# A change to a kernel

A Trainium2 kernel in Tile for eight cores. Each change is traced through the code before it is run; then its result is given, and at the end why.

## The inputs

From the reference program:

~~~python
kernel_name = 'mk_decoder_preln_d1_seqx_r8_6a9439'
~~~

The reference program's inputs, by name, type and shape, before any split over the cores:

~~~text
x: bfloat16 [4, 256, 128]
ctx_1024: bfloat16 [4, 64, 128]
L0_attn_w_qkv: bfloat16 [128, 384]
L0_attn_ln_w: bfloat16 [128]
L0_attn_w_proj: bfloat16 [128, 128]
L0_xattn_ln_gamma: bfloat16 [128]
L0_xattn_ln_beta: bfloat16 [128]
L0_xattn_w_q: bfloat16 [128, 1024]
L0_xattn_w_kv: bfloat16 [128, 2048]
L0_xattn_w_out: bfloat16 [1024, 128]
L0_xattn_b_out: bfloat16 [128]
L0_xattn_gate: bfloat16 [1]
L0_ffn_router_w: bfloat16 [16, 128]
L0_ffn_bias: bfloat16 [16]
L0_ffn_gate_w: bfloat16 [16, 128, 128]
L0_ffn_up_w: bfloat16 [16, 128, 128]
L0_ffn_down_w: bfloat16 [16, 128, 128]
L0_ffn_sh_gate_w: bfloat16 [128, 256]
L0_ffn_sh_up_w: bfloat16 [128, 256]
L0_ffn_sh_down_w: bfloat16 [256, 128]
~~~

## The kernel

This version passes the check below.

~~~python
import ml_dtypes
import numpy as np
import concourse.bass as bass
import concourse.tile as tile
from concourse import mybir
from concourse.libnrt import PhysicalAddress, get_dma_mask_from_physical, logical_to_physical_core_id
DP = ("core_a", "core_b", "hbm")
F32 = mybir.dt.float32
F32R = mybir.dt.float32r
F16 = mybir.dt.float16
BF = mybir.dt.bfloat16
I32 = mybir.dt.int32
ALU = mybir.AluOpType
ACT = mybir.ActivationFunctionType
AX = mybir.AxisListType
def input_shard_spec():
    return {
        "x": (("core_a", "core_b"), "hbm", None),
        "ctx_1024": (("core_a", "core_b"), None, None),
    }
def _mask(src, dst):
    return get_dma_mask_from_physical(src, dst)
def _consts():
    p = np.arange(128)
    mask_t = np.where((p[:, None] % 32) > np.arange(32)[None, :], -1e30, 0.0)
    mask_s = np.where(np.arange(32)[None, :] > (p[:, None] % 32), -1e30, 0.0)
    ones_bd = (p[:, None] // 32 == (np.arange(128)[None, :] // 8) % 4).astype(np.float64)
    blk2 = (p[:, None] // 64 == np.arange(2)[None, :]).astype(np.float64)
    c = np.concatenate([mask_t, mask_s, ones_bd, blk2], axis=1)
    return np.ascontiguousarray(c.astype(ml_dtypes.bfloat16))
def kernel(tc: tile.TileContext, ins: dict, outs: list) -> None:
    nc = tc.nc
    sp = nc.sync
    P = 128
    cst = nc.inline_tensor(_consts(), name="kconsts")
    low = nc.inline_tensor(
        np.ascontiguousarray(np.broadcast_to(np.r_[-2.0 - np.arange(16) * 2.0**-19, 3e38], (128, 17)).astype(np.float32)), name="klow"
    )
    with tc.sbuf_pool(name="sb", bufs=1) as sb, tc.psum_pool(name="ps", bufs=1) as ps:
        def st(shape, dt, name):
            return sb.tile(list(shape), dt, name=name)
        def bank(i, shape, dt, name):
            return ps.tile(list(shape), dt, name=name, tag="b%d" % i)
        mine = st([P, 128], BF, "mine")
        every = st([P, 8, 128], BF, "every")
        ET = mybir.EngineType
        nc.gpsimd.memset(every[:], 0.0)
        with tc.manual_schedule(engines={ET.PE, ET.DVE, ET.Activation, ET.Pool, ET.SP}):
            _body(tc, nc, ins, st, bank, cst, low, mine)
        with tc.collective(replica_groups=[list(range(8))], shared_outs=[every[:]], sems=1) as cc:
            (recv,) = cc.sems
            for arm in tc.SwitchCoreId([ET.Pool], n=128):
                node = arm.logical - arm.logical % 8
                r = arm.logical % 8
                src = arm.pa
                masks = {}
                for k in range(8):
                    masks[k] = _mask(logical_to_physical_core_id(node + k, arm.node_id_4), logical_to_physical_core_id(node, arm.node_id_4))
                dst = PhysicalAddress.from_phys(logical_to_physical_core_id(node, arm.node_id_4), node_id=arm.node_id_4)
                cc.remote_dma(
                    every[:, r, :],
                    mine[:],
                    remote_sem=recv,
                    pid=dst.pnc,
                    routing_id=dst.rid,
                    dma_engine_mask=masks[r],
                )
                if r == 0:
                    cc.wait_inc(recv, sum(bin(m).count("1") for m in masks.values()), acquire=[every[:]])
        sp.dma_start(out=outs[0][:, :, :].flatten_outer_dims().rearrange("(r p) f -> p r f", p=128), in_=every[:])
def _body(tc, nc, ins, st, bank, cst, low, mine):
    P = 128
    pe, act, dve, pool, sp = nc.tensor, nc.scalar, nc.vector, nc.gpsimd, nc.sync
    x_sb = st([P, 128], BF, "x_sb")
    wqkv = st([P, 384], BF, "wqkv")
    ctx = st([64, 128], BF, "ctx")
    cs_t = st([P, 194], BF, "cs_t")
    lnw = st([P, 128], BF, "lnw")
    wkv = st([P, 2048], BF, "wkv")
    wq2 = st([P, 1024], BF, "wq2")
    wp = st([P, 128], BF, "wp")
    wo2 = st([P, 8, 128], BF, "wo2")
    gb = st([P, 2], BF, "gb")
    gate = st([P, 1], BF, "gate")
    bo = st([P, 1], BF, "bo")
    rw = st([16, 128], BF, "rw")
    rbias = st([P, 16], BF, "rbias")
    masked = st([P, 17], F32, "masked")
    gw = st([P, 18, 128], BF, "gw")
    uw = st([P, 18, 128], BF, "uw")
    dw = st([P, 18, 128], BF, "dw")
    sp.dma_start(out=x_sb[:], in_=ins["x"][:, :, :].flatten_outer_dims())
    act.dma_start(out=wqkv[:], in_=ins["L0_attn_w_qkv"][:, :])
    sp.dma_start(out=ctx[:], in_=ins["ctx_1024"][:, :, :].flatten_outer_dims())
    act.dma_start(out=lnw[:], in_=ins["L0_attn_ln_w"][:].unsqueeze(0).broadcast_to([P, 128]))
    sp.dma_start(out=cs_t[:], in_=cst[:, :])
    sp.dma_start(out=wkv[:], in_=ins["L0_xattn_w_kv"][:, :])
    sp.dma_start(out=wq2[:], in_=ins["L0_xattn_w_q"][:, :])
    sp.dma_start(out=wp[:], in_=ins["L0_attn_w_proj"][:, :])
    sp.dma_start(out=wo2[:], in_=ins["L0_xattn_w_out"][:, :].rearrange("(j p) n -> p j n", p=128))
    sp.dma_start(out=gw[:, 16:18, :], in_=ins["L0_ffn_sh_gate_w"][:, :].rearrange("d (s f) -> d s f", s=2))
    sp.dma_start(out=uw[:, 16:18, :], in_=ins["L0_ffn_sh_up_w"][:, :].rearrange("d (s f) -> d s f", s=2))
    sp.dma_start(out=gw[:, 0:16, :], in_=ins["L0_ffn_gate_w"][:, :, :].rearrange("e d f -> d e f"))
    sp.dma_start(out=uw[:, 0:16, :], in_=ins["L0_ffn_up_w"][:, :, :].rearrange("e d f -> d e f"))
    sp.dma_start(out=dw[:, 16:18, :], in_=ins["L0_ffn_sh_down_w"][:, :].rearrange("(s f) d -> f s d", s=2))
    sp.dma_start(out=dw[:, 0:16, :], in_=ins["L0_ffn_down_w"][:, :, :].rearrange("e f d -> f e d"))
    ident_t = st([P, 128], BF, "ident")
    id16_t = st([P, 128], F16, "id16")
    onesf = st([P, 128], BF, "onesf")
    kh = st([P, 4, 136], F16, "kh")
    kl = st([P, 4, 136], F16, "kl")
    vh = st([P, 128], F16, "vh")
    sel = st([P, 4, 4, 32], F16, "sel")
    qh = st([P, 4, 160], F16, "qh")
    ql = st([P, 4, 160], F16, "ql")
    dve.memset(onesf[:], 1.0)
    pool.affine_select(
        out=ident_t[:], in_=onesf[:], pattern=[[-1, 128]], compare_op=ALU.is_equal, fill=0.0, base=0, channel_multiplier=1
    )
    pool.tensor_copy(id16_t[:], ident_t[:])
    ident, id16, ones = ident_t[:], id16_t[:], onesf[:]
    c5 = st([P, 4], F32, "c5")
    dve.memset(c5[:, 1:2], 1e-10)
    dve.memset(c5[:, 2:3], -0.5)
    for t in (kh, qh, kl, ql):
        dve.memset(t[:].rearrange("p a x -> p (a x)").bitcast(F32), 0.0)
    dve.tensor_copy(sel[:], id16_t[:].rearrange("p (g k) -> p g k", k=32).unsqueeze(2).broadcast_to([P, 4, 4, 32]))
    pool.dma_start(out=rw[:], in_=ins["L0_ffn_router_w"][:, :])
    pool.dma_start(out=gate[:], in_=ins["L0_xattn_gate"][:].unsqueeze(0).broadcast_to([P, 1]))
    pool.dma_start(out=gb[:, 0:1], in_=ins["L0_xattn_ln_gamma"][:].unsqueeze(1))
    pool.dma_start(out=gb[:, 1:2], in_=ins["L0_xattn_ln_beta"][:].unsqueeze(1))
    w2 = st([P, 128], F32, "w2")
    pool.tensor_tensor(out=w2[:], in0=lnw[:], in1=lnw[:], op=ALU.mult)
    pool.dma_start(out=rbias[:], in_=ins["L0_ffn_bias"][:].unsqueeze(0).broadcast_to([P, 16]))
    mask_t = cs_t[:, 0:32]
    mask_s = cs_t[:, 32:64]
    ones_bd = cs_t[:, 64:192]
    blk2 = cs_t[:, 192:194]
    act.preload_act_table_set("natural_log_exp_and_others")
    def kview(t):
        return t[:, :, 0:128].rearrange("p a (r e) -> p a r e", e=32)[:, :, :, 0:8]
    def qview(t):
        return t[:, :, 0:32]
    def kflat(t, a):
        return t[:].rearrange("p a x -> p (a x)")[:, a * 128:(a + 1) * 128]
    fill_rhs = ones.unsqueeze(1).broadcast_to([P, 2, 128])
    wcount = [0]
    def warm(n, b, m=128):
        t = bank(b, [P, 256], F32, "warm%d" % wcount[0])
        wcount[0] += 1
        for k in range(n):
            pe.matmul(t[0:m, :], ones[:, 0:m], fill_rhs, start=True, stop=True)
    warm(8, 7)
    xT_ps = bank(0, [P, 128], BF, "xT_ps")
    pe.transpose(xT_ps[:], x_sb[:], ident)
    xT = st([P, 128], BF, "xT")
    dve.tensor_copy(xT[:], xT_ps[:])
    warm(1, 7)
    cs_ps, csb, qkv = {}, {}, {}
    for c, o, cb, qb in (("k", 128, 2, 1), ("q", 0, 4, 5), ("v", 256, 6, 0)):
        cs_t2 = bank(cb, [P, 128], F32, "cs_" + c)
        qkv_t = bank(qb, [P, 128], F32, "qkv_" + c)
        cs_ps[c], qkv[c] = cs_t2, qkv_t
        pe.matmul(cs_t2[:], ones, wqkv[:, o:o + 128], start=True, stop=True)
        pe.matmul(qkv_t[:], xT[:], wqkv[:, o:o + 128], start=True, stop=True)
        csb[c] = st([P, 128], F32, "csb_" + c)
        act.copy(csb[c][:], cs_t2[:])
    cT_ps = bank(2, [P, 64], BF, "cT_ps")
    pe.transpose(cT_ps[:], ctx[:], ident[0:64, 0:64])
    cT = st([P, 64], BF, "cT")
    ST = [bank(3, [P, 256], F32, "STa"), bank(7, [P, 256], F32, "STb")]
    for t in ST:
        pe.matmul(t[:], ident, mask_t.unsqueeze(1).broadcast_to([P, 8, 32]), start=True, stop=False)
    warm(4, 4)
    stt = st([P, 6], F32, "stt")
    mv = st([P, 2], F32, "mv")
    nmu = st([P, 1], F32, "nmu")
    epsp = st([P, 1], F32, "epsp")
    kc = st([P, 128], F32, "kc")
    qc = st([P, 128], F32, "qc")
    vc = st([P, 128], F32, "vc")
    ss = st([P, 2], F32, "ss")
    ssq = st([P, 1], F32, "ssq")
    junk = st([P, 2, 128], F32, "junk")
    dve.bn_stats(stt[:], x_sb[:])
    dve.bn_aggr(mv[:], stt[:])
    dve.tensor_scalar(out=nmu[:], in0=mv[:, 0:1], scalar1=-1.0, scalar2=None, op0=ALU.mult)
    dve.tensor_scalar(out=epsp[:], in0=mv[:, 1:2], scalar1=1e-5, scalar2=1e-6, op0=ALU.add, op1=ALU.mult)
    dve.tensor_scalar(out=ss[:, 1:2], in0=mv[:, 1:2], scalar1=1e-5, scalar2=128.0 * (1.0 - 1e-6), op0=ALU.add, op1=ALU.mult)
    def center(dst, c):
        dve.scalar_tensor_tensor(out=dst[:], in0=csb[c][:], scalar=nmu[:], in1=qkv[c][:], op0=ALU.mult, op1=ALU.add)
    lnk = st([P, 2], F32, "lnk")
    lnq = st([P, 1], F32, "lnq")
    rk = st([P, 2], F32, "rk")
    rq = st([P, 1], F32, "rq")
    center(kc, "k")
    act.activation(out=junk[:, 1, :], in_=kc[:], func=ACT.Square, accum_out=ss[:, 0:1])
    center(qc, "q")
    dve.scalar_tensor_tensor(out=junk[:, 0, :], in0=qc[:], scalar=1.0, in1=qc[:], op0=ALU.mult, op1=ALU.mult, accum_out=ssq[:])
    act.activation(out=lnk[:], in_=ss[:], func=ACT.Ln, bias=epsp[:], scale=1.0 / 128)
    act.activation(out=lnq[:], in_=ssq[:], func=ACT.Ln, bias=epsp[:], scale=1.0 / 128)
    act.activation(out=rk[:], in_=lnk[:], func=ACT.Exp, scale=-0.5)
    act.activation(out=rq[:], in_=lnq[:], func=ACT.Exp, scale=-0.5)
    kw = st([P, 128], F32, "kw")
    center(vc, "v")
    dve.scalar_tensor_tensor(out=kw[:], in0=kc[:], scalar=float(8.0**-0.5), in1=w2[:], op0=ALU.mult, op1=ALU.mult)
    kr = "p (r a d) -> p a r d"
    qr = "p (r e) -> p r e"
    kw_v = kw[:].rearrange(kr, r=4, a=4)
    dve.tensor_scalar(out=kview(kh), in0=kw_v, scalar1=rk[:, 0:1], scalar2=None, op0=ALU.mult)
    act.activation(out=qview(qh), in_=qc[:].rearrange(qr, r=4), func=ACT.Copy, scale=rq[:])
    act.activation(out=vh[:], in_=vc[:], func=ACT.Copy, scale=rk[:, 1:2])
    kn = st([P, 128], F32, "kn")
    qn = st([P, 128], F32, "qn")
    dve.tensor_scalar(out=kn[:], in0=kw[:], scalar1=rk[:, 0:1], scalar2=None, op0=ALU.mult)
    dve.tensor_copy(cT[:], cT_ps[:])
    dve.tensor_tensor(out=kview(kl), in0=kn[:].rearrange(kr, r=4, a=4), in1=kview(kh), op=ALU.subtract)
    pool.tensor_scalar(out=qn[:], in0=qc[:], scalar1=rq[:], scalar2=None, op0=ALU.mult)
    pool.tensor_tensor(out=qview(ql), in0=qn[:].rearrange(qr, r=4), in1=qview(qh), op=ALU.subtract)
    pool.dma_start(out=bo[:], in_=ins["L0_xattn_b_out"][:].unsqueeze(1))
    pool.dma_start(out=masked[:], in_=low[:, :])
    def gv(t):
        return t[:].rearrange("p g (a k) -> p a g k", k=32)
    def pv(t, o):
        return t[:, o:o + 4, :].rearrange("p a (g k) -> p a g k", k=32)
    S = [bank(1, [P, 256], F32, "Sa"), None]
    thk_ps = bank(0, [P, 4, 128], F16, "thk_ps")
    tlk_ps = bank(2, [P, 4, 128], F16, "tlk_ps")
    kTh = st([P, 4, 128], F16, "kTh")
    qTh = st([P, 4, 128], F16, "qTh")
    kTl = st([P, 4, 128], F16, "kTl")
    qTl = st([P, 4, 128], F16, "qTl")
    mask_s8 = mask_s.unsqueeze(1).broadcast_to([P, 8, 32])
    pe.matmul(S[0][:], ident, mask_s8, start=True, stop=False)
    warm(1, 6)
    thq_ps = bank(4, [P, 4, 128], F16, "thq_ps")
    def transpose4(dst, src):
        for a in range(4):
            pe.transpose(dst[:, a, :], kflat(src, a), id16)
    transpose4(thk_ps, kh)
    transpose4(thq_ps, qh)
    transpose4(tlk_ps, kl)
    k2_ps = bank(5, [P, 8, 64], F32, "k2_ps")
    def k2_mm(lo, hi):
        for j in range(lo, hi):
            pe.matmul(k2_ps[:, j, :], wkv[:, 128 * j:128 * j + 128], cT[:], start=True, stop=True)
    k2_mm(0, 4)
    tlq_ps = bank(6, [P, 4, 128], F16, "tlq_ps")
    transpose4(tlq_ps, ql)
    k2_mm(4, 8)
    k2 = st([P, 8, 64], F16, "k2")
    v2 = st([P, 8, 64], F16, "v2")
    tg = st([P, 2], F32, "tg")
    bt = st([P, 1], F16, "bt")
    wsum = st([P, 1], F32, "wsum")
    wpc = st([P, 128], F16, "wpc")
    dve.tensor_copy(gv(kTh), pv(thk_ps, 0))
    dve.tensor_copy(gv(qTh), pv(thq_ps, 0))
    act.activation(out=tg[:, 0:1], in_=gate[:], func=ACT.Exp, scale=2.0)
    act.copy(gv(kTl), pv(tlk_ps, 0))
    dve.tensor_copy(gv(qTl), pv(tlq_ps, 0))
    act.activation(out=k2[:], in_=k2_ps[:], func=ACT.Copy, scale=0.125)
    act.activation(out=junk[:, 0, :], in_=wp[:], func=ACT.Copy, scale=-1.0 / 128, accum_out=wsum[:])
    S[1] = bank(0, [P, 256], F32, "Sb")
    pe.matmul(S[1][:], ident, mask_s8, start=True, stop=False)
    def gcols(g):
        return slice(128 * (g % 2), 128 * (g % 2) + 128)
    for g in range(4):
        pe.matmul(S[g // 2][:, gcols(g)], qTh[:, g, :], kTh[:, g, :], start=False, stop=(g % 2 == 1))
    for kt, qt in ((kTh, qTh), (kTl, qTh), (kTh, qTl)):
        for g in range(4):
            pe.matmul(ST[g // 2][:, gcols(g)], kt[:, g, :], qt[:, g, :], start=False, stop=False)
    nm = [st([P, 8], BF, "nm%d" % i) for i in range(2)]
    PT = [st([P, 2, 128], F16, "PT%d" % i) for i in range(2)]
    for i in range(2):
        dve.tensor_reduce(nm[i][:], S[i][:].rearrange("p (g k) -> p g k", k=32), axis=AX.X, op=ALU.max, negate=True)
        for g in range(2):
            for a in range(4):
                pe.matmul(
                    ST[i][32 * a:32 * a + 32, gcols(g)],
                    nm[i][:, 4 * g + a:4 * g + a + 1].broadcast_to([P, 32]),
                    ident,
                    start=False,
                    stop=(g == 1),
                )
        act.activation(out=PT[i][:].rearrange("p g c -> p (g c)"), in_=ST[i][:], func=ACT.Exp)
    act.activation(out=wpc[:], in_=wp[:], func=ACT.Identity, bias=wsum[:])
    vbh = st([P, 4, 128], F16, "vbh")
    vbh_ps = bank(4, [P, 4, 128], F32, "vbh_ps")
    for g in range(4):
        pe.matmul(vbh_ps[:, g, :], sel[:, g, :, :].rearrange("p a k -> p (a k)"), vh[:], start=True, stop=True)
    wqT_ps = bank(1, [P, 4, 128], BF, "wqT_ps")
    wqT2_ps = bank(6, [P, 4, 128], BF, "wqT2_ps")
    for j in range(4):
        pe.transpose(wqT_ps[:, j, :], wq2[:, 128 * j:128 * j + 128], ident)
    wqT = st([P, 8, 128], BF, "wqT")
    dve.tensor_scalar(out=tg[:, 0:1], in0=tg[:, 0:1], scalar1=1.0, scalar2=None, op0=ALU.add)
    dve.reciprocal(tg[:, 1:2], tg[:, 0:1])
    dve.tensor_scalar(out=tg[:, 0:1], in0=tg[:, 1:2], scalar1=-2.0, scalar2=1.0, op0=ALU.mult, op1=ALU.add)
    dve.tensor_tensor(out=vbh[:], in0=vbh_ps[:], in1=ones_bd.unsqueeze(1).broadcast_to([P, 4, 128]), op=ALU.mult)
    dve.tensor_copy(wqT[:, 0:4, :], wqT_ps[:])
    L_ps = bank(2, [P, 128], F32, "L_ps")
    for i in range(2):
        for r in range(4):
            pe.matmul(
                L_ps[32 * r:32 * r + 32, 64 * i:64 * i + 64],
                ones_bd[:, 32 * r:32 * r + 32],
                PT[i][:, :, 32 * r:32 * r + 32],
                start=True,
                stop=True,
            )
    x1t = bank(5, [P, 128], F32, "x1")
    x1 = x1t[:]
    pe.matmul(x1, ident, x_sb[:], start=True, stop=False, skip_group_check=True)
    rL = st([P, 128], F32, "rL")
    lnL = st([P, 128], F32, "lnL")
    act.activation(out=lnL[:], in_=L_ps[:], func=ACT.Ln)
    act.activation(out=rL[:], in_=lnL[:], func=ACT.Exp, scale=-1.0)
    for j in range(4):
        pe.transpose(wqT2_ps[:, j, :], wq2[:, 512 + 128 * j:640 + 128 * j], ident)
    yT = bank(3, [P, 128], F32, "yT")
    for g in range(4):
        for r in range(4):
            o = yT[32 * r:32 * r + 32, 32 * g:32 * g + 32]
            pe.matmul(o, vbh[:, g, 32 * r:32 * r + 32], PT[g // 2][:, g % 2, 32 * r:32 * r + 32], start=True, stop=True)
    v2_ps = bank(7, [P, 8, 64], F32, "v2_ps")
    idr = st([P, 128], F32R, "idr")
    pool.tensor_copy(idr[:], ident)
    cm = st([P, 128], BF, "cm")
    pool.tensor_scalar(out=cm[:], in0=ident, scalar1=-1.0 / 128, scalar2=None, op0=ALU.add)
    gbf = st([P, 2], F32, "gbf")
    pool.tensor_copy(gbf[:], gb[:])
    beta = st([P, 1], F16, "beta")
    pool.tensor_copy(beta[:], gb[:, 1:2])
    gs = st([P, 8], F32, "gs")
    pool.memset(gs[:, 4:8], -3e38)
    th1 = st([P, 17], F32, "th1")
    pool.memset(th1[:, 16:17], 2e-20)
    yn = st([P, 128], F16, "yn")
    dve.tensor_tensor(out=yn[:], in0=yT[:], in1=rL[:], op=ALU.mult)
    dve.tensor_copy(wqT[:, 4:8, :], wqT2_ps[:])
    G = st([P, 2, 512], F16, "G")
    U = st([P, 2, 4, 128], F16, "U")
    gps = [bank(2, [P, 8, 64], F32, "gp0"), bank(0, [P, 8, 64], F32, "gp1")]
    def g_mm(hf):
        for j in range(4 * hf, 4 * hf + 4):
            for par in range(2):
                pe.matmul(
                    gps[par][:, j, :], wqT[64 * par:64 * par + 64, j, :], k2[64 * par:64 * par + 64, j, :], start=True, stop=True
                )
    g_mm(0)
    for j in range(8):
        pe.matmul(v2_ps[:, j, :], wkv[:, 1024 + 128 * j:1024 + 128 * j + 128], cT[:], start=True, stop=True)
    act.copy(v2[:], v2_ps[:])
    pe.matmul(x1, yn[:], wp[:], start=False, stop=True, skip_group_check=True)
    x1T_t = bank(3, [P, 144], F32, "x1T")
    x1T = x1T_t[:, 0:128]
    pe.matmul(x1T, cm[:], xT[:], start=True, stop=False, skip_group_check=True)
    pe.matmul(x1T, wpc[:], yn[:], start=False, stop=True, skip_group_check=True)
    xg = st([P, 128], F32, "xg")
    rwT_ps = bank(4, [P, 16], BF, "rwT_ps")
    pe.transpose(rwT_ps[:], rw[:], ident[0:16, 0:16])
    rwT = st([P, 16], BF, "rwT")
    g_mm(1)
    seen = st([P, 8], F32, "seen")
    touched = [0]
    def touch(src):
        i = touched[0]
        touched[0] += 1
        dve.tensor_copy(seen[:, i:i + 1], src)
    def layer_stats(src, tag):
        s6 = st([P, 6], F32, "s6" + tag)
        m2 = st([P, 2], F32, "m2" + tag)
        dve.bn_stats(s6[:], src)
        dve.bn_aggr(m2[:], s6[:])
        return m2
    ups = [bank(6, [P, 4, 128], F32, "up0"), bank(7, [P, 4, 128], F32, "up1")]
    for par in range(2):
        for j in range(8):
            h2 = j % 2
            pe.matmul(
                ups[par][64 * h2:64 * h2 + 64, j // 2, :],
                v2[64 * par:64 * par + 64, j, :],
                wo2[64 * par:64 * par + 64, j, :],
                start=True,
                stop=True,
            )
    mv2 = layer_stats(x1, "b")
    dve.tensor_copy(G[:, 0, :], gps[0][:].rearrange("p j k -> p (j k)"))
    ln2 = st([P, 1], F32, "ln2")
    rstd2 = st([P, 1], F16, "rstd2")
    act.activation(out=ln2[:], in_=mv2[:, 1:2], func=ACT.Ln, bias=c5[:, 1:2], scale=1.0 + 1e-5)
    act.activation(out=rwT[:], in_=rwT_ps[:], func=ACT.Copy, scale=0.5)
    act.activation(out=rstd2[:], in_=ln2[:], func=ACT.Exp, scale=-0.5)
    act.activation(out=xg[:], in_=x1T, func=ACT.Copy, scale=gbf[:, 0:1])
    act.copy(G[:, 1, :], gps[1][:].rearrange("p j k -> p (j k)"))
    rB2 = bank(4, [P, 128], F32, "rB2")
    pe.matmul(rB2[:], rstd2[:].broadcast_to([P, 128]), id16, start=True, stop=True)
    xnT = st([P, 128], F16, "xnT")
    touch(xg[:, 0:1])
    dve.tensor_tensor(out=xnT[:], in0=rB2[:], in1=xg[:], op=ALU.mult)
    xnB = st([P, 128], F16, "xnB")
    act.activation(out=xnB[:], in_=xnT[:], func=ACT.Identity, bias=gbf[:, 1:2])
    act.activation(out=U[:, 0, :, :], in_=ups[0][:], func=ACT.Copy, scale=tg[:, 0:1])
    dve.tensor_scalar(out=U[:, 1, :, :], in0=ups[1][:], scalar1=tg[:, 0:1], scalar2=None, op0=ALU.mult)
    S2 = [bank(1, [P, 512], F32, "S2a"), None]
    pool.tensor_scalar(out=bt[:], in0=bo[:], scalar1=tg[:, 0:1], scalar2=None, op0=ALU.mult)
    bias2 = st([P, 4, 2, 4], F32, "bias2")
    bias2v = bias2[:].rearrange("p g d e -> p g (d e)")
    for d in range(2):
        pool.tensor_scalar(
            out=bias2[:, :, d, :], in0=rbias[:].rearrange("p (g e) -> p g e", e=4), scalar1=2.0, scalar2=1.0, op0=ALU.mult, op1=ALU.add
        )
    ST2 = [None] * 4
    def st2_bank(q, b):
        t = bank(b, [P, 2, 128], F32, "ST2_%d" % q)
        ST2[q] = t[:]
    st2_bank(0, 2)
    def st2_mm(q, rhs, first):
        for k in range(2):
            o = 256 * (q % 2) + 128 * k
            pe.matmul(ST2[q][:, k, :], G[:, q // 2, o:o + 128], rhs, start=first and k == 0, stop=False)
    def st2_mm64(q, rhs, first):
        for k in range(2):
            for h2 in range(2):
                o = 256 * (q % 2) + 128 * k + 64 * h2
                pe.matmul(
                    ST2[q][64 * h2:64 * h2 + 64, k, :], G[:, q // 2, o:o + 64], rhs, start=first and k == 0, stop=False
                )
    beta_b = beta[:].broadcast_to([P, 128])
    pe.matmul(S2[0][:], beta_b, G[:, 0, :], start=True, stop=False)
    pe.matmul(x1T_t[:, 128:144], ones, rwT[:], start=False, stop=True, skip_group_check=True)
    st2_mm(0, beta_b, True)
    pe.matmul(S2[0][:], xnT[:], G[:, 0, :], start=False, stop=True)
    st2_mm(0, xnT[:], False)
    S2[1] = bank(4, [P, 512], F32, "S2b")
    pe.matmul(S2[1][:], xnB[:], G[:, 1, :], start=True, stop=True)
    st2_bank(1, 0)
    st2_mm(1, xnB[:], True)
    nrs = st([P, 16], F32, "nrs")
    act.activation(out=nrs[:], in_=x1T_t[:, 128:144], func=ACT.Copy, scale=-1.0)
    nm2 = [st([P, 4], BF, "nm2_%d" % q) for q in range(4)]
    PT2 = [st([P, 2, 128], F16, "PT2_%d" % q)[:] for q in range(4)]
    rl = [st([P, 4], F16, "rl_%d" % q)[:] for q in range(4)]
    PN = [st([P, 2, 128], F16, "PN_%d" % q) for q in range(4)]
    l_ps = [None] * 4
    rlB = [None] * 4
    LB = [1, 2, 4, 0]
    def row_max(q):
        o = 256 * (q % 2)
        dve.tensor_reduce(
            nm2[q][:], S2[q // 2][:, o:o + 256].rearrange("p (h k) -> p h k", k=64), axis=AX.X, op=ALU.max, negate=True
        )
    def sub_max(q):
        for j in range(4):
            h2 = j % 2
            pe.matmul(
                ST2[q][64 * h2:64 * h2 + 64, j // 2, :],
                nm2[q][:, j:j + 1].broadcast_to([P, 64]),
                ident,
                start=False,
                stop=(j >= 2),
            )
    def denominators_mm(q):
        l_ps[q] = bank(LB[q], [P, 4], F32, "l_ps%d" % q)
        for k in range(2):
            for th2 in range(2):
                pe.matmul(
                    l_ps[q][64 * th2:64 * th2 + 64, 2 * k:2 * k + 2],
                    PT2[q][:, k, 64 * th2:64 * th2 + 64],
                    blk2,
                    start=True,
                    stop=True,
                )
    def recip(q):
        with nc.allow_low_precision(reason="fp16 softmax denominators"):
            dve.reciprocal(rl[q], l_ps[q][:])
    def spread(q):
        rlB[q] = bank(LB[q], [P, 2, 128], F16, "rlB%d" % q)
        for j in range(4):
            h2 = j % 2
            pe.transpose(rlB[q][64 * h2:64 * h2 + 64, j // 2, :], rl[q][:, j:j + 1].broadcast_to([P, 64]), id16)
    def norm_p(q):
        dve.tensor_tensor(out=PN[q][:], in0=rlB[q][:], in1=PT2[q], op=ALU.mult)
    def exp_p(q):
        act.activation(out=PT2[q], in_=ST2[q], func=ACT.Exp)
    st2_bank(2, 6)
    st2_bank(3, 7)
    row_max(0)
    sub_max(0)
    exp_p(0)
    st2_mm64(2, xnB[:], True)
    row_max(1)
    sub_max(1)
    exp_p(1)
    st2_mm64(3, xnB[:], True)
    row_max(2)
    row_max(3)
    lgm2 = st([P, 16], F16, "lgm2")
    dve.tensor_scalar(out=lgm2[:], in0=nrs[:], scalar1=mv2[:, 0:1], scalar2=-1.0, op0=ALU.mult, op1=ALU.mult)
    sub_max(2)
    exp_p(2)
    denominators_mm(0)
    sub_max(3)
    exp_p(3)
    act.preload_act_table_set("silu_and_others")
    denominators_mm(1)
    recip(0)
    recip(1)
    spread(0)
    norm_p(0)
    denominators_mm(2)
    recip(2)
    spread(1)
    denominators_mm(3)
    recip(3)
    norm_p(1)
    spread(2)
    norm_p(2)
    def u_mm(q):
        for k in range(2):
            for h in range(2):
                pe.matmul(
                    x1t[64 * h:64 * h + 64, :],
                    PN[q][:, k, 64 * h:64 * h + 64],
                    U[:, q // 2, 2 * (q % 2) + k, :],
                    start=False,
                    stop=(q == 3 and k == 1),
                    skip_group_check=True,
                )
    def uT_mm(q):
        for k in range(2):
            for h in range(2):
                pe.matmul(
                    x1T_t[64 * h:64 * h + 64, 0:128],
                    U[:, q // 2, 2 * (q % 2) + k, 64 * h:64 * h + 64],
                    PN[q][:, k, :],
                    start=False,
                    stop=(q == 3 and k == 1),
                    skip_group_check=True,
                )
    spread(3)
    norm_p(3)
    u_mm(0)
    for h in range(2):
        pe.matmul(
            x1t[64 * h:64 * h + 64, :], bt[:].broadcast_to([P, 64]), id16, start=False, stop=False, skip_group_check=True
        )
    u_mm(1)
    u_mm(2)
    for h in range(2):
        o = slice(64 * h, 64 * h + 64)
        pe.matmul(x1T_t[o, 0:128], id16_t[:, o], bt[:].broadcast_to([P, 128]), start=False, stop=False, skip_group_check=True)
    u_mm(3)
    for q in range(4):
        uT_mm(q)
    s63 = st([P, 6], F32, "s6c")
    mv3 = st([P, 2], F32, "m2c")
    xh = st([P, 128], BF, "xh")
    xl = st([P, 128], BF, "xl")
    dve.bn_stats(s63[:], x1)
    act.copy(xh[:], x1T)
    dve.bn_aggr(mv3[:], s63[:])
    rstd3 = st([P, 1], F32R, "rstd3")
    v3 = st([P, 1], F32, "v3")
    dve.tensor_scalar(out=v3[:], in0=mv3[:, 1:2], scalar1=1e-5, scalar2=None, op0=ALU.add)
    pool.tensor_tensor(out=rstd3[:], in0=v3[:], in1=c5[:, 2:3], op=ALU.pow)
    lgm3 = st([P, 16], F16, "lgm3")
    dve.tensor_scalar(out=lgm3[:], in0=nrs[:], scalar1=mv3[:, 0:1], scalar2=None, op0=ALU.mult)
    dmur = st([P, 1], F16, "dmur")
    dve.tensor_tensor(out=dmur[:], in0=mv2[:, 0:1], in1=mv3[:, 0:1], op=ALU.subtract)
    dve.tensor_tensor(out=xl[:], in0=x1T, in1=xh[:], op=ALU.subtract)
    warm(3, 7)
    lg = bank(4, [P, 16], F32, "lg")
    pe.matmul(lg[:], id16, lgm2[:], start=True, stop=False)
    pe.matmul(lg[:], xh[:], rwT[:], start=False, stop=False)
    pe.matmul(lg[:], id16, lgm3[:], start=False, stop=False)
    pe.matmul(lg[:], xl[:], rwT[:], start=False, stop=True)
    pe.matmul(x1T, dmur[:].broadcast_to([P, 128]), id16, start=False, stop=True, skip_group_check=True)
    xc = st([P, 128], F32, "xc")
    rB3 = bank(0, [P, 128], F32, "rB3")
    pe.matmul(rB3[:], rstd3[:].broadcast_to([P, 128]), idr[:], start=True, stop=True)
    th = st([P, 16], F32, "th")
    act.activation(out=th[:], in_=lg[:], func=ACT.Tanh, scale=rstd3[:].bitcast(F32))
    dve.tensor_copy(xc[:], x1T)
    warm(3, 7)
    hT = st([P, 128], BF, "hT")
    s2 = st([P, 4, 2, 4], F32, "s2")
    thv = th[:].rearrange("p (g e) -> p g e", e=4)
    dve.tensor_tensor(out=s2[:], in0=thv.unsqueeze(2).broadcast_to([P, 4, 2, 4]), in1=bias2[:], op=ALU.add)
    dve.tensor_tensor(out=hT[:], in0=rB3[:], in1=xc[:], op=ALU.mult)
    grp = [(16, 2), (0, 4), (4, 4), (8, 4), (12, 4)]
    GB = [3, 1, 2, 0, 2]
    UB = [3, 6, 7, 1, 0]
    gp_t, up_t, sg_t, a1_t, us_t, a2_t = [{} for _ in range(6)]
    def gateup(i):
        gate_mm(i)
        up_mm(i)
    def gate_mm(i):
        e0, n = grp[i]
        if i == 0:
            both = bank(3, [P, 4, 128], F32, "gups0")
            gp_t[0], up_t[0] = both[:, 0:2, :], both[:, 2:4, :]
        else:
            gp_t[i] = bank(GB[i], [P, n, 128], F32, "gps%d" % i)
        for k in range(n):
            pe.matmul(gp_t[i][:, k, :], gw[:, e0 + k, :], hT[:], start=True, stop=True)
    def up_mm(i):
        e0, n = grp[i]
        if i > 0:
            up_t[i] = bank(UB[i], [P, n, 128], F32, "ups%d" % i)
        for k in range(n):
            pe.matmul(up_t[i][:, k, :], uw[:, e0 + k, :], hT[:], start=True, stop=True)
    def silu(i):
        sg_t[i] = st([P, grp[i][1], 128], BF, "sg%d" % i)
        act.activation(out=sg_t[i][:], in_=gp_t[i][:], func=ACT.Silu)
    def up_copy(i):
        us_t[i] = st([P, grp[i][1], 128], BF, "us%d" % i)
        act.copy(us_t[i][:], up_t[i][:])
    def a1(i, eng):
        a1_t[i] = st([P, grp[i][1], 128], BF, "a1%d" % i)
        eng.tensor_tensor(out=a1_t[i][:], in0=us_t[i][:] if i in us_t else up_t[i][:], in1=sg_t[i][:], op=ALU.mult)
    s2f = s2[:].rearrange("p g d e -> p g (d e)")
    pr = st([P, 4, 6], F32, "pr")
    dve.tensor_tensor(out=pr[:, :, 0:4], in0=s2f[:, :, 0:4], in1=s2f[:, :, 1:5], op=ALU.add)
    dve.tensor_tensor(out=pr[:, :, 4:6], in0=s2f[:, :, 0:2], in1=s2f[:, :, 2:4], op=ALU.add)
    dve.tensor_scalar(out=th1[:, 0:16], in0=th[:], scalar1=1.0, scalar2=None, op0=ALU.add)
    dve.tensor_reduce(gs[:, 0:4], pr[:], axis=AX.X, op=ALU.max)
    gate_mm(1)
    silu(1)
    gate_mm(2)
    silu(2)
    up_mm(2)
    up_copy(2)
    a1(2, pool)
    up_mm(1)
    gate_mm(3)
    silu(3)
    t8 = st([P, 8], F32, "t8")
    dve.max(t8[:], gs[:])
    gm = st([P, 4], I32, "gm")
    dve.tensor_scalar(out=gm[:], in0=gs[:, 0:4], scalar1=t8[:, 1:2], scalar2=None, op0=ALU.is_ge)
    dve.copy_predicated(
        masked[:, 0:16].rearrange("p (g e) -> p g e", e=4), gm[:].unsqueeze(2).broadcast_to([P, 4, 4]), s2f[:, :, 0:4]
    )
    e8 = st([P, 8], F32, "e8")
    dve.max(e8[:], masked[:, 0:16])
    tw = st([P, 17], BF, "tw")
    tws = st([P, 1], F32, "tws")
    dve.scalar_tensor_tensor(out=tw[:], in0=masked[:], scalar=e8[:, 3:4], in1=th1[:], op0=ALU.is_ge, op1=ALU.mult, accum_out=tws[:])
    cB = [None] * 5
    def spread_cw(g, b):
        cB[g] = bank(b, [P, 4, 128], BF, "cB%d" % g)
        for k in range(4):
            e = 4 * g - 4 + k
            pe.transpose(cB[g][:, k, :], tw[:, e:e + 1].broadcast_to([P, 128]), ident)
    def down(i, src, acc, first, last):
        e0, n = grp[i]
        for k in range(n):
            pe.matmul(acc, src[:, k, :], dw[:, e0 + k, :], start=first and k == 0, stop=last and k == n - 1, skip_group_check=True)
    up_mm(3)
    spread_cw(1, 4)
    a1(1, dve)
    gateup(0)
    silu(0)
    up_copy(0)
    a1(0, pool)
    spread_cw(3, 6)
    gate_mm(4)
    silu(4)
    up_mm(4)
    up_copy(4)
    x2s = st([P, 128], F32, "x2s")
    routed = bank(7, [P, 128], F32, "routed")
    def a2(i, lo=0, hi=4):
        if lo == 0:
            a2_t[i] = st([P, 4, 128], BF, "a2%d" % i)
        dve.tensor_tensor(out=a2_t[i][:, lo:hi, :], in0=cB[i][:, lo:hi, :], in1=a1_t[i][:, lo:hi, :], op=ALU.mult)
    rt1 = st([P, 1], F32, "rt1")
    rtw = st([P, 1], F32, "rtw")
    touch(cB[1][:, 3, 0:1])
    a2(1)
    spread_cw(2, 4)
    dve.reciprocal(rt1[:], tws[:])
    a1(3, dve)
    touch(cB[3][:, 3, 0:1])
    a2(3)
    down(1, a2_t[1], routed[:], True, False)
    spread_cw(4, 1)
    down(0, a1_t[0], x1, False, True)
    act.activation(out=rtw[:], in_=rt1[:], func=ACT.Copy, scale=2.5)
    act.copy(x2s[:], x1)
    down(3, a2_t[3], routed[:], False, False)
    a2(2)
    down(2, a2_t[2], routed[:], False, False)
    a1(4, dve)
    touch(cB[4][:, 3, 0:1])
    a2(4, 0, 3)
    a2(4, 3, 4)
    touch(x2s[:, 0:1])
    down(4, a2_t[4], routed[:], False, True)
    dve.scalar_tensor_tensor(out=mine[:], in0=routed[:], scalar=rtw[:], in1=x2s[:], op0=ALU.mult, op1=ALU.add)
~~~

## The check

Each version is built for the chip and then run in the instruction-level simulator with its race detector on. The run must end, and the outputs must be finite and agree with the reference within bounds. A version can fail by a data race, a semaphore race, a deadlock, NaN or inf, wrong values, a read of memory that it has not written, or a refusal by the build. The simulator fills memory that was never written with NaN and refuses most reads of bytes that still belong to an earlier tile. Tile gives a tile its slot at its first write; tiles of one tag take their slots in the order in which the code first writes them, while other ready work may be reordered; a deadlock over slots is found when the kernel is built.

## Change 1, to the kernel above

~~~diff
--- before.py
+++ after.py
@@ -61,12 +61,12 @@
                     every[:, r, :],
                     mine[:],
                     remote_sem=recv,
-                    pid=dst.pnc,
+                    pid=dst.pnc if r < 4 else arm.pa.pnc,
                     routing_id=dst.rid,
-                    dma_engine_mask=masks[r],
+                    dma_engine_mask=0xFFFF,
                 )
                 if r == 0:
-                    cc.wait_inc(recv, sum(bin(m).count("1") for m in masks.values()), acquire=[every[:]])
+                    cc.wait_inc(recv, sum(bin(m).count("1") for k, m in masks.items() if k < 4), acquire=[every[:]])
         sp.dma_start(out=outs[0][:, :, :].flatten_outer_dims().rearrange("(r p) f -> p r f", p=128), in_=every[:])
 def _body(tc, nc, ins, st, bank, cst, low, mine):
     P = 128
~~~

### Trace

1. Hunk, line by line.
 - `pid=dst.pnc if r < 4 else arm.pa.pnc`: the target core of each sender's write into `every[:, r, :]` ([128, 128] BF, 32 KiB) and of its `recv` increments.
 - `dma_engine_mask=0xFFFF`: 16 engines for every sender instead of `masks[r]`.
 - `cc.wait_inc(recv, ...)`: the count on core 0 now sums the mask bits of k = 0..3 only.
 - No PSUM bank, pool tag or shape in `_body` changes.

2. Who sends where? In arm r = 0, `dst.pnc` is the group's first core, so it writes its own slot 0. Arms r = 1, 2, 3 write slots 1, 2, 3 of core 0. In arm r = 4 the pid is `arm.pa.pnc`, the core's own number, so slot 4 of its own `every` is written and its own `recv` is raised. Arms 5, 6 and 7 do the same with their own slots. `routing_id=dst.rid` stays that of the first core; how it combines with another pid is not printed, so the plain reading (own core) is taken.

3. What does core 0's `every` hold? `nc.gpsimd.memset(every[:], 0.0)` fills all eight slots. Slots 0..3 receive data; slots 4..7 receive nothing. The final `sp.dma_start(out=outs[0]...)` would write 512 rows of real data and 512 rows of zeros from core 0. In the passing version only core 0 ever held the whole result, so its copy must carry the answer. Values would therefore be wrong if the run reached the comparison. No uninitialised bytes are involved, since the memset covers every slot.

4. Does core 0's wait ever hang? Four senders times 16 engines give 64 increments if each engine posts one, as the former bit-count wait implies. The wait is the sum of four bit counts, each at most 16, so at most 64. It is always reachable; no deadlock there.

5. Can core 0's wait be met too early? If all four masks are 0xFFFF, the wait is 64 and exact. If any mask has fewer bits, for example 8 each, the wait is 32 of 64: any 32 increments from the four senders satisfy it, and a slot may still be in flight when SP reads it. The Trainium skill's DMA page says that only the full count means all data landed. The bit counts come from `_mask`, which returns `get_dma_mask_from_physical(src, dst)`, whose body is not printed, so this fault is possible and not certain.

6. What orders the reads on cores 4..7? Take r = 5. Pool issues the `remote_dma` from `mine[:]` to its own `every[:, 5, :]`, raising its own `recv`. The only wait that acquires `every` is inside `if r == 0:`, so arm 5 has none. SP then issues the output copy with `in_=every[:]`, which reads all eight slots, slot 5 included. Could the trailing copy be ordered by the issue on Pool? Issue is not landing; the same DMA page says a DMA that reads bytes an earlier DMA writes must wait on its completion semaphore. The increments of `recv` are that semaphore, and no instruction on core 5 waits on it. In the passing version this was harmless: nobody wrote `every` on cores 1..7 after the memset. Now the write of slot 5 and SP's read of it overlap unordered.

7. Could a local dependency on the destination close it? The send names `every[:, r, :]` as a destination on a remote core, and arrival is expressed only through `recv` and `acquire=[every[:]]`. No printed line gives cores 4..7 that acquire. The suspicion stands: four cores have an unordered write and read.

8. Remaining places. `recv` on cores 4..7 is raised to 16 and never waited for; whether a later clear is unordered with it is not shown. `mine` is still written by the last DVE instruction of `_body` before the send reads it. Operands remain legal SBUF addresses within [128, 8, 128].

9. Weighing. The unordered write and read of `every` on cores 4..7 follows from the printed lines whatever the masks hold, and the race detector would meet it before values are compared. The early wait on core 0 depends on mask bits. The zero slots 4..7 are certain but appear only at the comparison. The forecast is a data race on `every`, with wrong values or a semaphore race on `recv` as the alternatives.

Verdict before the run: it fails with a data race (chance of passing: 3 in 100).

### Result

The version failed with a semaphore race.

~~~text
concourse.bass_interp.WorkerRaceCondition: Worker process crashed during simulation: 7 (exit code 1)
Worker 7 raised bass_rust.SemaphoreRace: SP (I-2092) waits for semaphore $101 collective_0_88 >= 64, which counts Pool (I-1547) (incremented it to 80), but core 6 (I-840), which incremented it to 16, is not ordered after it: on hardware it may land before the wait and be what the wait sees instead.
~~~

## Why change 1 failed

Another version passed the same check. Against the failing version (the hunks that bear on the fault; 7 others are left out):

~~~diff
--- before.py
+++ after.py
@@ -42,33 +42,33 @@
         def bank(i, shape, dt, name):
             return ps.tile(list(shape), dt, name=name, tag="b%d" % i)
         mine = st([P, 128], BF, "mine")
-        every = st([P, 8, 128], BF, "every")
+        near = st([P, 2, 2, 128], BF, "near")
+        far = st([P, 2, 2, 128], BF, "far")
         ET = mybir.EngineType
-        nc.gpsimd.memset(every[:], 0.0)
         with tc.manual_schedule(engines={ET.PE, ET.DVE, ET.Activation, ET.Pool, ET.SP}):
-            _body(tc, nc, ins, st, bank, cst, low, mine)
-        with tc.collective(replica_groups=[list(range(8))], shared_outs=[every[:]], sems=1) as cc:
-            (recv,) = cc.sems
+            _body(tc, nc, ins, st, bank, cst, low, mine, (near, far))
+        with tc.collective(replica_groups=[list(range(8))], shared_outs=[near[:], far[:]], sems=2) as cc:
             for arm in tc.SwitchCoreId([ET.Pool], n=128):
-                node = arm.logical - arm.logical % 8
                 r = arm.logical % 8
-                src = arm.pa
-                masks = {}
-                for k in range(8):
-                    masks[k] = _mask(logical_to_physical_core_id(node + k, arm.node_id_4), logical_to_physical_core_id(node, arm.node_id_4))
-                dst = PhysicalAddress.from_phys(logical_to_physical_core_id(node, arm.node_id_4), node_id=arm.node_id_4)
-                cc.remote_dma(
-                    every[:, r, :],
-                    mine[:],
-                    remote_sem=recv,
-                    pid=dst.pnc if r < 4 else arm.pa.pnc,
-                    routing_id=dst.rid,
-                    dma_engine_mask=0xFFFF,
-                )
+                phys = [logical_to_physical_core_id(arm.logical - r + k, arm.node_id_4) for k in range(8)]
+                masks = [get_dma_mask_from_physical(k, phys[0]) for k in phys]
+                to = PhysicalAddress.from_phys(phys[0], node_id=arm.node_id_4)
+                land, sem = (near, cc.sems[0]) if r < 4 else (far, cc.sems[1])
+                pieces = []
+                for g in range(4):
+                    for i in range(2):
+                        o = 32 * g + 16 * i
+                        d = 64 * (r % 2) + 16 * g
+                        dst = bass.Dst(land[d:d + 16, r // 2 % 2, i, :], rid=to.rid, pnc=to.pnc, write_sem=sem.sem)
+                        pieces.append(([bass.Src(mine[o:o + 16, :])], [dst]))
+                cc.remote_dma_fused([bass.RemoteDMATransfer(dma_engine_mask=masks[r], pieces=pieces)])
                 if r == 0:
-                    cc.wait_inc(recv, sum(bin(m).count("1") for k, m in masks.items() if k < 4), acquire=[every[:]])
-        sp.dma_start(out=outs[0][:, :, :].flatten_outer_dims().rearrange("(r p) f -> p r f", p=128), in_=every[:])
-def _body(tc, nc, ins, st, bank, cst, low, mine):
+                    for h, t in ((0, near), (1, far)):
+                        cc.wait_inc(cc.sems[h], sum(bin(m).count("1") for m in masks[4 * h:4 * h + 4]), acquire=[t[:]])
+        rows = outs[0][:, :, :].flatten_outer_dims().rearrange("(h s p i) f -> h p s (i f)", h=2, s=2, i=2)
+        sp.dma_start(out=rows[0], in_=near[:].rearrange("p s i f -> p s (i f)"))
+        sp.dma_start(out=rows[1], in_=far[:].rearrange("p s i f -> p s (i f)"))
+def _body(tc, nc, ins, st, bank, cst, low, mine, landing):
     P = 128
     pe, act, dve, pool, sp = nc.tensor, nc.scalar, nc.vector, nc.gpsimd, nc.sync
     x_sb = st([P, 128], BF, "x_sb")
~~~

The cause is `pid=dst.pnc if r < 4 else arm.pa.pnc`, beside an unchanged `routing_id=dst.rid`. For r = 4..7 the write and its `recv` increments go to a core other than the group's first, where no arm announces them.

Only arm r = 0 announces a count. Its sum over k < 4 is the 64 of the message. SP's output copy follows the switch, and after the join it waits for the largest total over the arms. The join pads the other cores, a settled rule of the tools.

On worker 7 the numbers fit 16 from core 6 plus a pad of 64 by Pool (I-1547), giving 80. SP (I-2092) needs 64, and nothing orders the 16 after that wait or after the pad. That core 6's increment landed on its own core, the `arm.pa.pnc` of its arm, is likely; the message does not name the route.

The repair takes `rid=to.rid, pnc=to.pnc` from one address, `phys[0]`, for all eight senders, and counts each half on its own semaphore. Stray increments vanish: a cure.

Separately, core 0 never receives slots 4..7, so wrong values would follow (not run).

On a chip the padded wait for 64 is still met on worker 7.

The trace in hindsight. Step 6 went wrong: "no instruction on core 5 waits on it". It took `if r == 0:` as limiting the wait to core 0. `sp.dma_start(... in_=every[:])` stands after the join and reads the acquired buffer, so on every core it waits for arm 0's total, padded by the join. Step 7 repeats the slip with "No printed line gives cores 4..7 that acquire", and step 8 with "never waited for". A wait of 64 that the padding fills, on a semaphore that an unannounced 16 also raises, is a semaphore race when nothing orders the 16 against the wait or the padding. Step 9 ranked the data race first on the strength of these steps. The stray write may indeed be unordered with SP's read, since the pad alone meets the wait, but the detector reported the semaphore.

Step 2 chose "own core" although only `pid` changed and `routing_id` kept the first core's value; the message has core 6 raising a semaphore in worker 7's report, which fits it.

Step 5's early wait on core 0 falls away: a sum of 64 over four masks of at most 16 bits forces 16 bits in each, matching `0xFFFF`.

Step 3's zero slots 4..7 were sound but come later. The passing version does not have that fault, since all eight senders target `phys[0]`.

To carry over. When a change redirects a remote send, list for every core which increments arrive, which arm announces them and what total a read after the join waits for; an arrival that no announced count includes, on a semaphore that such a wait reads, is reported as a semaphore race when nothing orders it against that wait or the increments that the wait counts.
